# A change to a kernel

A Trainium2 kernel in raw Bass. Each change is traced through the code before it is run; then its result is given, and at the end why.

## The inputs

From the reference program:

~~~python
kernel_name = 'mk_adj_ffn_d4_adj_r2_a8bc15'
~~~

The reference program's inputs, by name, type and shape:

~~~text
x: float32 [1354, 128]
adj: float32 [1354, 1354]
L0_gnn_W1: float32 [64, 128]
L0_gnn_W2: float32 [64, 64]
L0_gnn_W3: float32 [64, 128]
L0_gnn_U1: float32 [2, 128, 128]
L0_gnn_U2: float32 [2, 128, 128]
L0_gnn_ln_g: float32 [128]
L0_gnn_ln_b: float32 [128]
L0_ffn_router_w: float32 [8, 128]
L0_ffn_w1: float32 [8, 128, 128]
L0_ffn_b1: float32 [8, 128]
L0_ffn_w2: float32 [8, 128, 128]
L0_ffn_b2: float32 [8, 128]
L1_gnn_W: float32 [128, 128]
L1_gnn_a: float32 [64, 1]
L1_gnn_gamma: float32 [128]
L1_gnn_beta: float32 [128]
L1_ffn_sW1: float32 [128, 128]
L1_ffn_sb1: float32 [128]
L1_ffn_sW2: float32 [128, 128]
L1_ffn_sb2: float32 [128]
L1_ffn_sW3: float32 [128, 128]
L1_ffn_sb3: float32 [128]
L1_ffn_eW1: float32 [4, 128, 128]
L1_ffn_eb1: float32 [4, 128]
L1_ffn_eW2: float32 [4, 128, 64]
L1_ffn_eb2: float32 [4, 64]
L1_ffn_eW3: float32 [4, 64, 128]
L1_ffn_eb3: float32 [4, 128]
L1_ffn_gW: float32 [128, 4]
L1_ffn_gb: float32 [4]
L2_gnn_W: float32 [128, 128]
L2_gnn_b: float32 [128]
L2_gnn_S: float32 [256]
L2_ffn_gamma: float32 [128]
L2_ffn_beta: float32 [128]
L2_ffn_Wr: float32 [128, 8]
L2_ffn_br: float32 [8]
L2_ffn_W1: float32 [8, 128, 256]
L2_ffn_b1: float32 [8, 256]
L2_ffn_W2: float32 [8, 256, 128]
L2_ffn_b2: float32 [8, 128]
L3_gnn_Wqkv: float32 [128, 384]
L3_gnn_bqkv: float32 [384]
L3_gnn_Wout: float32 [128, 128]
L3_gnn_bout: float32 [128]
L3_gnn_graph_bias: float32 [1, 1, 1]
L3_ffn_Wg: float32 [8, 128]
L3_ffn_bg: float32 [8]
L3_ffn_W1: float32 [8, 512, 128]
L3_ffn_b1: float32 [8, 512]
L3_ffn_W2: float32 [8, 128, 512]
L3_ffn_b2: float32 [8, 128]
~~~

## The kernel

This version passes the check below. Parts that the changes do not touch are left out, as marked.

~~~python
import math
from contextlib import ExitStack
import concourse.bass as bass
from concourse import mybir
F32 = mybir.dt.float32
ALU = mybir.AluOpType
ACT = mybir.ActivationFunctionType
AX = mybir.AxisListType
P = 128
N = 1354
T = (N + P - 1) // P
NP = T * P
BANK = 512
CHUNKS = [(0, 512), (512, 512), (1024, N - 1024)]
PCHUNKS = [(0, 512), (512, 512), (1024, NP - 1024)]
# ... lines 16 to 24 left out
class Core:
# ... lines 26 to 28 left out
        self.ps = ctx.enter_context(nc.psum_tensor("psum", [P, 8, BANK], F32))
        def sb(name, shape):
            return ctx.enter_context(nc.sbuf_tensor(name, shape, F32))
        self.x = sb("x", [P, T, P])
        self.n = sb("n", [P, T, P])
        self.nf = sb("nf", [P, NP])
# ... lines 35 to 39 left out
    def sems(self, *names):
        return [self.sem(n) for n in names]
# ... lines 42 to 45 left out
    def idle_products(self, pe, count, bank=7):
        for _ in range(count):
# ... lines 48 to 51 left out
class Chain:
    def __init__(self, nc, engine, sem):
        self.nc, self.engine, self.sem, self.count = nc, engine, sem, 0
# ... lines 55 to 57 left out
    def mark(self, ins):
        self.count += 1
        ins.then_inc(self.sem, 1)
def per_node(column):
    return column.unsqueeze(2).broadcast_to([P, T, P])
def over_tiles(row, width=P):
    return row.unsqueeze(1).broadcast_to([P, T, width])
# ... lines 65 to 81 left out
def turn_tiles(pe, core, src, turned, first_bank=0):
    nc = core.nc
    for g, (a, b) in enumerate(GROUPS):
        for t in range(a, b):
# ... lines 86 to 92 stand in the diff
    with ExitStack() as ctx:
        def sb(n, shape):
            return ctx.enter_context(nc.sbuf_tensor(f"{name}_{n}", shape, F32))
        centred, square = sb("centred", [P, by_dve, P]), sb("square", [P, T, P])
        total, neg_mean, sums, var, root, rstd, t1, shift = [sb(f"stat{i}", [P, T]) for i in range(8)]
        gain = sb("gain", [P, 2])
        (steps, mean_ready, squared, var_ready, root_ready, rstd_ready, scaled_dve, scaled_act, turned, nf_ready,
         loaded) = core.sems(*[f"{name}_{s}" for s in (
             "steps", "mean_ready", "squared", "var_ready", "root_ready", "rstd_ready", "scaled_dve",
             "scaled_act", "turned", "nf_ready", "affine")])
        with nc.Block() as block:
            @block.vector
            def _(dve):
                chain = Chain(nc, dve, steps)
                some = slice(0, by_dve)
# ... lines 108 to 110 left out
                rep = neg_mean[:, some].unsqueeze(2).broadcast_to([P, by_dve, P])
# ... lines 112 to 128 left out
                a, w = PCHUNKS[2]
                dve.wait_ge(turned, 3)
                if affine is None:
                    nc.vector.tensor_copy(core.nf[:, a:a + w], core.banks(2, 1, w)).then_inc(nf_ready, 1)
                else:
                    dve.wait_ge(loaded, 32)
                    nc.vector.tensor_scalar(core.nf[:, a:a + w], core.banks(2, 1, w), gain[:, 0:1], gain[:, 1:2],
                                            ALU.mult, ALU.add).then_inc(nf_ready, 1)
            @block.sync
            def _(sp):
                if affine is not None:
                    for i in range(2):
                        sp.dma_start(gain[:, i:i + 1], affine[i]).then_inc(loaded, 16)
                if prefetch is not None:
                    prefetch(sp)
            @block.scalar
            def _(act):
                nc.scalar.activation(root[:, 0:1], core.ident[:, 0:1], ACT.Sqrt).then_inc(squared, 1)
                act.wait_ge(squared, 1)
                act.wait_ge(mean_ready, 1)
                for t in range(by_dve, T):
                    nc.scalar.activation(square[:, t, :], core.x[:, t, :], ACT.Square, bias=neg_mean[:, t:t + 1],
# ... lines 151 to 156 stand in the diff
                        nc.scalar.activation(core.n[:, t, :], core.x[:, t, :], ACT.Identity, bias=shift[:, t:t + 1],
                                             scale=rstd[:, t:t + 1]).then_inc(scaled_act, 1)
                for g in range(2):
                    act.wait_ge(turned, g + 1)
                    a, w = PCHUNKS[g]
                    if affine is None:
                        nc.scalar.activation(core.nf[:, a:a + w], core.banks(g, 1, w), ACT.Copy).then_inc(nf_ready, 1)
                    else:
                        act.wait_ge(loaded, 32)
                        nc.scalar.activation(core.nf[:, a:a + w], core.banks(g, 1, w), ACT.Identity,
                                             bias=gain[:, 1:2], scale=gain[:, 0:1]).then_inc(nf_ready, 1)
# ... lines 168 to 173 stand in the diff
                        if t in scaled_by_dve:
                            pe.wait_ge(scaled_dve, done)
                        else:
                            pe.wait_ge(scaled_act, t + 1 - done)
                        mm = nc.tensor.transpose(core.ps[:, g, (t - a) * P:(t - a + 1) * P], core.n[:, t, :],
                                                 core.ident[:])
                    mm.then_inc(turned, 1)
# ... lines 181 to 187 left out
class Router:
    LOGITS, OUT = 7, 4
    def __init__(self, core, ctx, name, experts, wr, bias, b_out, comb, second_softmax, add_n, extra, feats):
        self.core, self.nc, self.experts, self.cols = core, core.nc, experts, experts + extra
        self.comb, self.second_softmax, self.add_n, self.extra, self.feats = comb, second_softmax, add_n, extra, feats
        def sb(n, shape):
            return ctx.enter_context(core.nc.sbuf_tensor(f"{name}_{n}", shape, F32))
# ... lines 195 to 199 left out
        (self.loaded, self.logits_made, self.steps, self.exp_in, self.exp_out, self.comb_ready, self.turned,
         self.combt_ready, self.biased, self.bias_added) = core.sems(
            *[f"{name}_{s}" for s in ("loaded", "logits", "rsteps", "exp_in", "exp_out", "comb_ready",
                                      "comb_turned", "combt_ready", "bias_out", "bias_added")])
        self.loads = [(self.w[:], wr), (self.bo[:], b_out)]
        if bias is not None:
            self.loads.append((self.brow[:], bias.partition_broadcast(P)))
    def load(self, sp):
        for dst, src in self.loads:
            sp.dma_start(dst, src).then_inc(self.loaded, 16)
    def logits(self, pe):
        pe.wait_ge(self.loaded, 16 * len(self.loads))
# ... lines 212 to 244 left out
        nc, core, comb, experts, cols = self.nc, self.core, self.comb, self.experts, self.cols
# ... lines 246 to 290 left out
def ffn_stage(core, name, affine, router_inputs, experts, parts, func, w1, b1, w2, comb, feats):
# ... lines 292 to 294 left out
    with ExitStack() as ctx:
        def sb(n, shape):
            return ctx.enter_context(nc.sbuf_tensor(f"{name}_{n}", shape, F32))
# ... lines 298 to 304 left out
        def load(sp):
# ... lines 306 to 311 left out
        with nc.Block() as block:
# ... lines 313 to 346 left out
            def _(act):
                act.wait_ge(b_in, 16)
                for e in range(experts):
                    if e >= 2:
                        act.wait_ge(y_made, 3 * (e - 1))
                    for c in range(parts):
                        for j, (a, w) in enumerate(PCHUNKS):
                            u = e * U + 3 * c + j
                            act.wait_ge(h_made, u + 1)
                            nc.scalar.activation(hid[:, e % 2, c, a:a + w], core.ps[:, HB + u % 4, 0:w], func,
                                                 bias=b1s[:, e, c:c + 1]).then_inc(h_kept, 1)
                    if e == 0:
                        router.exponentials(act)
                    if e == 1:
                        router.keep(act)
            @block.vector
            def _(dve):
                router.choose(dve)
                router.add_biases(dve)
                for e in range(experts):
                    for g, (a, b) in enumerate(GROUPS):
                        dve.wait_ge(y_made, 3 * e + g + 1)
                        if e >= 1:
                            dve.wait_ge(y_added, 3 * (e - 1) + g + 1)
                        else:
                            dve.wait_ge(router.comb_ready, 1)
                            dve.wait_ge(router.bias_added, g + 1)
                        for t in range(a, b):
                            add = nc.vector.scalar_tensor_tensor(
                                out=core.x[:, t, :], in0=core.ps[:, YB + g, (t - a) * P:(t - a + 1) * P],
                                scalar=comb[:, t, e:e + 1], in1=core.x[:, t, :], op0=ALU.mult, op1=ALU.add)
                        add.then_inc(y_added, 1)
def deep_ffn_stage(core, name, router_inputs, experts, w1, b1, w2, b2, w3, comb, feats):
    nc = core.nc
    with ExitStack() as ctx:
        def sb(n, shape):
            return ctx.enter_context(nc.sbuf_tensor(f"{name}_{n}", shape, F32))
# ... lines 384 to 387 left out
        loaded, h1_made, h1_kept, h2_made, h2_kept, y_made, y_added = core.sems(
            *[f"{name}_{s}" for s in ("loaded", "h1_made", "h1_kept", "h2_made", "h2_kept", "y_made", "y_added")])
        loads = [(w1s, w1), (w2s, w2), (w3s, w3), (b1s, b1), (b2s, b2)]
# ... lines 391 to 394 left out
        at = {le: 3 * i for i, le in enumerate(order)}
        def load(sp):
# ... lines 397 to 400 left out
        with nc.Block() as block:
            @block.tensor
            def _(pe):
                router.logits(pe)
                pe.wait_ge(loaded, 16 * len(loads))
                def free_bank(u):
                    if u >= 4:
                        layer, e = order[(u - 4) // 3]
# ... lines 409 to 446 left out
            def _(act):
                act.wait_ge(loaded, 16 * len(loads))
                for layer, e in order:
                    made, kept, b, h = (h1_made, h1_kept, b1s, h1) if layer == 1 else (h2_made, h2_kept, b2s, h2)
# ... lines 451 to 464 left out
            def _(dve):
                router.choose(dve)
                router.add_biases(dve)
                for e in range(experts):
                    for g, (a, b) in enumerate(GROUPS):
                        dve.wait_ge(y_made, 3 * e + g + 1)
                        if e >= 1:
                            dve.wait_ge(y_added, 3 * (e - 1) + g + 1)
                        else:
                            dve.wait_ge(router.comb_ready, 1)
                            dve.wait_ge(router.bias_added, g + 1)
                        for t in range(a, b):
                            add = nc.vector.scalar_tensor_tensor(
                                out=core.x[:, t, :], in0=core.ps[:, YB + g, (t - a) * P:(t - a + 1) * P],
                                scalar=comb[:, t, e:e + 1], in1=core.x[:, t, :], op0=ALU.mult, op1=ALU.add)
                        add.then_inc(y_added, 1)
# ... lines 481 to 485 left out
        self.heads, self.count = heads, heads * T
# ... lines 487 to 506 left out
class Mixing:
    TURN, OUT = 3, 6
    def __init__(self, core, ctx, name, items, values, width, out, out_width, source=None):
        nc = self.nc = core.nc
        self.core, self.items, self.values, self.width = core, items, values, width
        self.out, self.out_width = out, out_width
        if source is None:
            self.probs = ctx.enter_context(nc.sbuf_tensor(f"{name}_probs", [P, 2, NP], F32))
# ... lines 515 to 554 left out
def project_stage(core, name, feats, loads, by_feature, by_node):
    nc = core.nc
    loaded, made, kept, node_made, node_kept = core.sems(
        *[f"{name}_{s}" for s in ("loaded", "made", "kept", "node_made", "node_kept")])
    def load(sp):
        for dst, src in loads:
            sp.dma_start(dst, src).then_inc(loaded, 16)
    layernorm_stage(core, f"{name}_ln", None, load)
    with nc.Block() as block:
        @block.tensor
        def _(pe):
            pe.wait_ge(loaded, 16 * len(loads))
            for i, (out, w, scale, bias) in enumerate(by_feature):
                for j, (a, c) in enumerate(PCHUNKS):
                    if i:
                        pe.wait_ge(kept, 3 * (i - 1) + j + 1)
                    nc.tensor.matmul(core.ps[:, j, 0:c], w, feats[:, a:a + c], start=True, stop=True).then_inc(made, 1)
            for i, (out, w, bias) in enumerate(by_node):
                for g, (a, b) in enumerate(GROUPS):
                    if i:
                        pe.wait_ge(node_kept, 3 * (i - 1) + g + 1)
                    for t in range(a, b):
                        mm = nc.tensor.matmul(core.ps[:, 3 + g, (t - a) * P:(t - a + 1) * P],
                                              feats[:, t * P:(t + 1) * P], w, start=True, stop=True)
                    mm.then_inc(node_made, 1)
        @block.scalar
        def _(act):
            act.wait_ge(loaded, 16 * len(loads))
            for i, (out, w, scale, bias) in enumerate(by_feature):
                for j, (a, c) in enumerate(PCHUNKS):
                    act.wait_ge(made, 3 * i + j + 1)
                    if bias is None:
                        nc.scalar.activation(out[:, a:a + c], core.ps[:, j, 0:c], ACT.Copy, scale=scale).then_inc(kept, 1)
                    else:
                        nc.scalar.activation(out[:, a:a + c], core.ps[:, j, 0:c], ACT.Identity,
                                             bias=bias).then_inc(kept, 1)
        @block.vector
        def _(dve):
            dve.wait_ge(loaded, 16 * len(loads))
            for i, (out, w, bias) in enumerate(by_node):
                for g, (a, b) in enumerate(GROUPS):
                    dve.wait_ge(node_made, 3 * i + g + 1)
                    y = core.banks(3 + g, 1, (b - a) * P).rearrange("p (t c) -> p t c", c=P)
                    if bias is None:
                        nc.vector.tensor_copy(out[:, a:b, 0:P], y).then_inc(node_kept, 1)
                    else:
                        rep = bias.unsqueeze(1).broadcast_to([P, b - a, P])
                        nc.vector.tensor_tensor(out[:, a:b, 0:P], y, rep, ALU.add).then_inc(node_kept, 1)
def row_attention(core, h, layer, out):
    nc = core.nc
    name = f"g{layer}"
    heads, slope = (4, 0.2) if layer == 1 else (1, 0.01)
    unlinked, self_loops = (ALU.is_le, False) if layer == 1 else (ALU.is_equal, True)
    dh = P // heads
    items = [(t, hd) for t in range(T) for hd in range(heads)]
    masked_slots = 6 if heads > 1 else 3
    columns = heads > 1
    probs_slots, turned_slots, links_slots, value_bank = 2, 6 if columns else 2, 2, 6
    bend = slope / (1.0 - slope)
# ... lines 614 to 624 stand in the diff
        turned_probs = sb("turned_probs", [P, turned_slots, NP])
        row_max, neg_src, top, neg_max, sums, inv = [sb(n, [P, T * heads]) for n in (
            "row_max", "neg_src", "top", "neg_max", "sums", "inv")]
# ... lines 628 to 665 stand in the diff
                for t in range(2, T):
                    sp.wait_ge(mask_made, per_mask * (t - 1))
# ... lines 668 to 692 stand in the diff
                        mm = nc.tensor.matmul(core.ps[:, g, (t - a) * P:(t - a + 1) * P],
                                              core.nf[:, t * P:(t + 1) * P], w[:], start=True, stop=True)
                    mm.then_inc(node_made, 1)
# ... lines 696 to 702 stand in the diff
                        pe.wait_ge(kept, k - 1)
                    for j in range(T):
                        mm = nc.tensor.transpose(core.ps[:, 3 * (k % 2) + j // 4, (j % 4) * P:(j % 4 + 1) * P],
                                                 probs[:, k % probs_slots, j * P:(j + 1) * P], core.ident[:])
                    mm.then_inc(turned, 1)
                def mix(k):
                    t, hd = items[k]
                    if hd == 0 and t >= 2:
                        pe.wait_ge(taken, t - 1)
                    pe.wait_ge(kept, k + 1)
                    cols = slice(hd * dh, (hd + 1) * dh)
                    for j in range(T):
                        mm = nc.tensor.matmul(core.ps[:, value_bank + t % 2, cols],
                                              turned_probs[:, k % turned_slots, j * P:(j + 1) * P], ht[:, j, cols],
                                              start=(j == 0), stop=(j == T - 1))
                    mm.then_inc(mixed, 1)
                def mix_columns(t):
                    if t >= 1:
                        pe.wait_ge(raw_kept, t)
                    pe.wait_ge(kept, heads * (t + 1))
                    for j in range(T):
                        depth = P if j < T - 1 else N - j * P
                        for hd in range(heads):
                            rows = slice(hd * dh, (hd + 1) * dh)
                            nc.tensor.matmul(core.ps[rows, 6, 0:P], ht[0:depth, j, rows],
                                             turned_probs[0:depth, (t * heads + hd) % turned_slots, j * P:(j + 1) * P],
                                             start=(j == 0), stop=(j == T - 1))
                    pe.wait_ge(spread, t + 1)
                    nc.tensor.transpose(core.ps[:, 6, P:2 * P], inv_rep[:, t % 2, :], core.ident[:]).then_inc(mixed, 1)
                def turn_back(t):
                    pe.wait_ge(scaled_made, t + 1)
                    if t >= 1:
                        pe.wait_ge(taken, t)
                    nc.tensor.transpose(core.ps[:, 7, 0:P], scaled[:, t % 2, :], core.ident[:]).then_inc(back_turned, 1)
# ... lines 737 to 744 left out
                else:
                    for k in range(len(items) + 1):
                        if k < len(items):
                            turn(k)
                        if k >= 1:
# ... lines 750 to 769 stand in the diff
                    act.wait_ge(inv_made, t + 1)
                    if t >= 2:
                        act.wait_ge(mixed, t - 1)
                    nc.scalar.activation(inv_rep[:, t % 2, :].rearrange("p (h d) -> p h d", d=dh),
                                         inv[:, t * heads:(t + 1) * heads].unsqueeze(2).broadcast_to([P, heads, dh]),
                                         ACT.Copy).then_inc(spread, 1)
                def keep_raw(t):
                    act.wait_ge(mixed, t + 1)
                    if t >= 2:
                        act.wait_ge(scaled_made, t - 1)
                    nc.scalar.activation(raw[:, t % 2].rearrange("p i c -> p (i c)"), core.ps[:, 6, 0:2 * P],
                                         ACT.Copy).then_inc(raw_kept, 1)
                def take_back(t):
                    act.wait_ge(back_turned, t + 1)
                    nc.scalar.activation(out[:, t, :], core.ps[:, 7, 0:P], ACT.Copy).then_inc(taken, 1)
                for k in range(len(items) + (4 if columns else 1)):
                    if k < len(items):
                        t, hd = items[k]
                        act.wait_ge(rectified, k + 1)
                        act.wait_ge(shifted, t + 1)
                        if k >= probs_slots:
                            act.wait_ge(turned, k - probs_slots + 1)
                        nc.scalar.activation(probs[:, k % probs_slots, 0:N], masked[:, k % masked_slots, :], ACT.Exp,
                                             bias=neg_max[:, k:k + 1], scale=1.0 - slope,
                                             accum_out=sums[:, k:k + 1]).then_inc(exp_made, 1)
                    if 1 <= k <= len(items):
# ... lines 796 to 798 left out
                        nc.scalar.activation(turned_probs[:, (k - 1) % turned_slots, :],
                                             core.banks(3 * ((k - 1) % 2), 3, NP), ACT.Copy).then_inc(kept, 1)
# ... lines 801 to 803 left out
                        if k % heads == 1:
                            keep_raw(k // heads - 1)
                        if k % heads == 3:
                            take_back(k // heads - 1)
# ... lines 808 to 814 stand in the diff
                def make_mask(t):
                    dve.wait_ge(adj_in[t % 2], 16 * (t // 2 + 1))
                    if t >= 2:
                        dve.wait_ge(maxed, heads * (t - 1))
                    nc.vector.tensor_scalar(mask[:, t % 2, :], links[:, t % 2, :], 0.0, MASKED, unlinked,
                                            ALU.mult).then_inc(mask_made, 1)
                    if self_loops:
                        dve.wait_ge(cleared, 2)
                        dve.wait_ge(mask_made, 2 * t + 1)
                        nc.vector.tensor_tensor(mask[:, t % 2, t * P:(t + 1) * P], mask[:, t % 2, t * P:(t + 1) * P],
                                                other[:], ALU.mult).then_inc(mask_made, 1)
                def biggest(k):
                    t, hd = items[k]
# ... lines 828 to 835 stand in the diff
                    nc.vector.scalar_tensor_tensor(out=here, in0=dst[:, items[k][1], :], scalar=neg_src[:, k:k + 1],
                                                   in1=here, op0=ALU.max, op1=ALU.add).then_inc(rectified, 1)
                def shift(t):
                    ks = slice(t * heads, (t + 1) * heads)
                    dve.wait_ge(maxed, heads * (t + 1))
                    nc.vector.scalar_tensor_tensor(out=top[:, ks], in0=row_max[:, ks], scalar=1.0 / bend,
                                                   in1=neg_src[:, ks], op0=ALU.mult, op1=ALU.max).then_inc(top_made, 1)
                    dve.wait_ge(top_made, 2 * t + 1)
                    nc.vector.tensor_tensor(top[:, ks], top[:, ks], row_max[:, ks], ALU.add).then_inc(top_made, 1)
                    dve.wait_ge(top_made, 2 * t + 2)
                    nc.vector.tensor_scalar(neg_max[:, ks], top[:, ks], -(1.0 - slope), None,
                                            ALU.mult).then_inc(shifted, 1)
                def take_out(t):
                    ks = slice(t * heads, (t + 1) * heads)
                    dve.wait_ge(exp_made, heads * (t + 1))
# ... lines 851 to 853 left out
                    y = core.ps[:, value_bank + t % 2, 0:P].rearrange("p (h d) -> p h d", d=dh)
                    nc.vector.tensor_tensor(out[:, t, :].rearrange("p (h d) -> p h d", d=dh), y,
                                            inv[:, ks].unsqueeze(2).broadcast_to([P, heads, dh]),
                                            ALU.mult).then_inc(taken, 1)
                def invert(t):
                    ks = slice(t * heads, (t + 1) * heads)
                    dve.wait_ge(exp_made, heads * (t + 1))
                    nc.vector.reciprocal(inv[:, ks], sums[:, ks]).then_inc(inv_made, 1)
                def scale(t):
                    dve.wait_ge(raw_kept, t + 1)
                    if t >= 2:
                        dve.wait_ge(back_turned, t - 1)
                    nc.vector.tensor_tensor(scaled[:, t % 2, :], raw[:, t % 2, 0, :], raw[:, t % 2, 1, :],
# ... lines 867 to 884 stand in the diff
                    y = core.banks(g, 1, (b - a) * P).rearrange("p (t c) -> p t c", c=P)
                    if layer == 2:
                        rep = bias_rep[:].unsqueeze(1).broadcast_to([P, b - a, P])
                        ins = nc.vector.tensor_tensor(ht[:, a:b, :], y, rep, ALU.add)
                    else:
                        ins = nc.vector.tensor_copy(ht[:, a:b, :], y)
                    ins.then_inc(ht_kept, 1)
                for k in range(len(items) + 3):
                    if k < len(items):
                        t, hd = items[k]
                        if k + heads < len(items):
                            biggest(k + heads)
                            if hd == heads - 1:
# ... lines 898 to 908 left out
def gat_norm_stage(core, name, out, gain_dram, shift_dram):
    nc = core.nc
    with ExitStack() as ctx:
        def sb(n, shape):
            return ctx.enter_context(nc.sbuf_tensor(f"{name}_{n}", shape, F32))
        centred, square, stats = sb("centred", [P, T, P]), sb("square", [P, T, P]), sb("stats", [P, 6, T])
        gain, shift = sb("gain", [P, P]), sb("shift", [P, P])
        steps, loaded, var_ready, root_ready, n_ready = core.sems(
# ... lines 917 to 919 left out
            def _(sp):
                sp.dma_start(gain[:], gain_dram.partition_broadcast(P)).then_inc(loaded, 16)
                sp.dma_start(shift[:], shift_dram.partition_broadcast(P)).then_inc(loaded, 16)
            @block.scalar
            def _(act):
                act.wait_ge(var_ready, 1)
                nc.scalar.activation(stats[:, 3, :], stats[:, 2, :], ACT.Sqrt).then_inc(root_ready, 1)
            @block.vector
            def _(dve):
                chain = Chain(nc, dve, steps)
                normalise(chain, dve, out, out, centred[:], square[:], stats, var_ready, root_ready, n_ready)
                dve.wait_ge(n_ready, 1)
                dve.wait_ge(loaded, 32)
                chain.link(nc.vector.tensor_tensor(out, out, over_tiles(gain[:]), ALU.mult))
                chain.link(nc.vector.tensor_tensor(out, out, over_tiles(shift[:]), ALU.add))
                chain.link(nc.vector.tensor_tensor(core.x[:], core.x[:], out, ALU.add))
def gat_sigmoid_stage(core, name, out):
    nc = core.nc
    steps, exp_ready = core.sems(*[f"{name}_{s}" for s in ("steps", "exp_ready")])
    with nc.Block() as block:
        @block.vector
        def _(dve):
            chain = Chain(nc, dve, steps)
            dve.wait_ge(exp_ready, 1)
            chain.link(nc.vector.tensor_scalar(out, out, 1.0, None, ALU.add))
            chain.link(nc.vector.reciprocal(out, out))
            chain.link(nc.vector.tensor_tensor(core.x[:], core.x[:], out, ALU.add))
        @block.scalar
        def _(act):
            nc.scalar.activation(out, out, ACT.Exp, scale=-1.0).then_inc(exp_ready, 1)
# ... lines 950 to 964 left out
        self.at = {u: n for n, u in enumerate(self.order)}
# ... lines 966 to 972 left out
        return self.at[u] in self.by_act
    def kept_before(self, n, by):
        return len([m for m in by if m <= n])
def masked_attention(core, h):
    nc = core.nc
    name, heads = "g3", 4
    dh = P // heads
    last = N - (T - 1) * P
    scale = float(dh) ** -0.5
# ... lines 982 to 989 left out
    with ExitStack() as ctx:
        def sb(n, shape):
            return ctx.enter_context(nc.sbuf_tensor(f"{name}_{n}", shape, F32))
# ... lines 993 to 996 left out
        links, edge, bias = sb("links", [P, 3, NP]), sb("edge", [P, NP]), sb("bias", [P, 2, NP])
        masked, probs = sb("masked", [P, slots, N]), sb("probs", [P, slots, NP])
        turned_probs = sb("turned_probs", [P, turned_slots, blocks, P])
        neg_max, sums, inv = [sb(n, [P, T * heads]) for n in ("neg_max", "sums", "inv")]
# ... lines 1001 to 1009 left out
        loads = [(w[:], h["g3_w"].rearrange("p (c k) -> p c k", k=P)), (qk_bias[:, 0:1], b[0:P].unsqueeze(1)),
# ... lines 1011 to 1015 left out
        def load(sp):
# ... lines 1017 to 1024 left out
        with nc.Block() as block:
            @block.sync
            def _(sp):
                for t in range(3, T):
                    sp.wait_ge(bias_made, t - 2)
                    load_links(sp, t)
# ... lines 1031 to 1116 left out
            def _(act):
                act.wait_ge(loaded, 16 * len(loads))
                for j, (a, c) in enumerate(PCHUNKS):
                    act.wait_ge(made, j + 1)
                    nc.scalar.activation(kf[:, a:a + c], core.ps[:, 3 + j, 0:c], ACT.Identity,
                                         bias=qk_bias[:, 1:2]).then_inc(k_kept, 1)
                act.wait_ge(small, 2)
                for j, (a, c) in enumerate(PCHUNKS):
                    act.wait_ge(made, 3 + j + 1)
                    nc.scalar.activation(q[:, a:a + c], core.ps[:, j, 0:c], ACT.Identity, bias=nq_bias[:, 0:1],
                                         scale=-scale).then_inc(q_kept, 1)
                act.wait_ge(cleared, 1)
                for p in range(1, pairs + 3):
                    if p <= pairs:
                        for k in (2 * p - 2, 2 * p - 1):
# ... lines 1132 to 1135 left out
                            nc.scalar.activation(probs[:, k % slots, 0:N], masked[:, k % slots, :], ACT.Exp,
                                                 bias=neg_max[:, k:k + 1], scale=-1.0,
# ... lines 1138 to 1228 left out
        def sb(n, shape, dtype=F32):
            return ctx.enter_context(nc.sbuf_tensor(f"{name}_{n}", shape, dtype))
# ... lines 1231 to 1234 left out
        row_max, neg_max, zeros = sb("row_max", [P, T]), sb("neg_max", [P, T]), sb("zeros", [P, N])
        loaded, low_made, q_made, k_made, low_kept, q_parts, k_parts, rests, stacked, scored, maxed, negated, done = core.sems(
            *[f"{name}_{s}" for s in ("loaded", "low_made", "q_made", "k_made", "low_kept", "q_parts", "k_parts",
                                      "rests", "stacked", "scored", "maxed", "negated", "done")])
        with nc.Block() as block:
            @block.sync
            def _(sp):
                sp.dma_start(w1[:], w["w1"]).then_inc(loaded, 16)
                for i in range(2):
                    sp.dma_start(w2[:, i, :], w["w2"]).then_inc(loaded, 16)
                    sp.dma_start(w3[:, i, :], w["w3"]).then_inc(loaded, 16)
# ... lines 1246 to 1320 left out
        def sb(n, shape, dtype=F32):
            return ctx.enter_context(nc.sbuf_tensor(f"{name}_{n}", shape, dtype))
# ... lines 1323 to 1334 left out
            def _(sp):
                sp.dma_start(w1[:], w["w1"]).then_inc(loaded, 16)
                for i in range(2):
                    sp.dma_start(w2[:, i, :], w["w2"]).then_inc(loaded, 16)
                    sp.dma_start(w3[:, i, :], w["w3"]).then_inc(loaded, 16)
# ... lines 1340 to 1409 left out
def select_stage(core, name, step, probs, sums, cand, below, thr, kept_sum, run_pe, run_act, run_sp,
# ... lines 1411 to 1417 left out
    with ExitStack() as ctx:
        def sb(n, shape, dtype=F32):
            return ctx.enter_context(nc.sbuf_tensor(f"{name}_{n}", shape, dtype))
# ... lines 1421 to 1424 left out
        largest, keep, before = sb("largest", [P, T, 8]), sb("keep", [P, T, 8]), sb("before", [P, T, 9])
# ... lines 1426 to 1433 left out
        with nc.Block() as block:
            @block.sync
            def _(sp):
                run_sp(sp)
            @block.tensor
            def _(pe):
                run_pe(pe, probs_ready)
            @block.scalar
            def _(act):
                def halve(i):
                    act.wait_ge(middle_set, i + 1)
                    for n, t in enumerate(range(first_act, T)):
                        done = 2 * (i * BY_ACT + n)
                        nc.scalar.activation(below[:, t, 0:N], probs[:, t, 0:N], ACT.Relu, bias=neg_middle[:, t:t + 1],
                                             accum_out=relu_sum[:, t:t + 1]).then_inc(summed, 1)
                        if done:
                            act.wait_ge(summed, done)
                        nc.scalar.activation(junk, probs[:, t, 0:N], ACT.Sign, bias=neg_middle[:, t:t + 1],
                                             accum_out=sign_sum[:, t:t + 1]).then_inc(summed, 1)
                run_act(act, halvings, halve)
            @block.vector
            def _(dve):
# ... lines 1456 to 1556 left out
                for part, (a, b) in enumerate(SELECT_PARTS[step]):
# ... lines 1558 to 1561 left out
                    for r in range(rounds):
# ... lines 1563 to 1566 left out
                        if r + 1 < rounds:
                            for t in range(a, b):
                                ins = nc.vector.match_replace(cand[:, t, 0:8 * segments], ordered[:, t, eight],
# ... lines 1570 to 1613 left out
def propagation_layer(core, h):
    nc = core.nc
    TURN, OUT = 3, 6
    with ExitStack() as ctx:
        def sb(n, shape, stack=ctx):
            return stack.enter_context(nc.sbuf_tensor(f"g0_{n}", shape, F32))
        x1 = sb("x1", [P, T, P + 1])
        z = x1[:, :, 0:P]
        with ExitStack() as inner:
# ... lines 1623 to 1651 left out
            with ExitStack() as second:
# ... lines 1653 to 1672 left out
                def run_act(act, halvings, halve):
                    def take(t):
                        act.wait_ge(inv_made, t + 1)
                        act.wait_ge(mixed, t + 1)
                        nc.scalar.activation(xa[:, t, 0:P], core.ps[:, OUT + t % 2, 0:P], ACT.Copy,
                                             scale=inv[:, t:t + 1]).then_inc(taken, 1)
# ... lines 1679 to 1701 left out
            with ExitStack() as second:
# ... lines 1703 to 1721 left out
                def run_pe(pe, probs_ready):
# ... lines 1723 to 1738 left out
                    def turn_links(n):
                        made = (xf, x1)[n]
# ... lines 1741 to 1771 left out
                def run_act(act, halvings, halve):
# ... lines 1773 to 1796 left out
                    for t in range(T):
                        nc.scalar.activation(xf[:, t, 0:P], xf[:, t, 0:P], ACT.Copy,
                                             scale=inv_links[:, t:t + 1]).then_inc(xf_made, 1)
                    keep_links(0)
                    for t in range(T):
                        act.wait_ge(spread, T + t + 1)
                        nc.scalar.activation(x1[:, t, 0:P], core.ps[:, 3 + (T + t) % 2, 0:P], ACT.Copy,
                                             scale=inv_links[:, t:t + 1]).then_inc(spread_kept, 1)
# ... lines 1805 to 1838 left out
    loaded, cleared = core.sems("x_loaded", "x_cleared")
    with nc.Block() as block:
        @block.vector
        def _(dve):
            nc.vector.memset(core.x[:, T - 1, :], 0.0).then_inc(cleared, 1)
        @block.sync
        def _(sp):
            full = (T - 1) * P
            sp.dma_start(core.x[:, 0:T - 1, :], x[0:full, :].rearrange("(t p) d -> p t d", p=P)).then_inc(loaded, 16)
            sp.dma_start(core.ident[:], identity).then_inc(loaded, 16)
            sp.wait_ge(cleared, 1)
            sp.dma_start(core.x[0:N - full, T - 1, :], x[full:N, :]).then_inc(loaded, 16)
            sp.wait_ge(loaded, 48)
# ... lines 1852 to 1856 left out
        def _(sp):
            full = (T - 1) * P
            sp.dma_start(out[0:full, :].rearrange("(t p) d -> p t d", p=P), core.x[:, 0:T - 1, :]).then_inc(stored, 16)
            sp.dma_start(out[full:N, :], core.x[0:N - full, T - 1, :]).then_inc(stored, 16)
            sp.wait_ge(stored, 32)
def program(nc, h, out, only=None):
    with ExitStack() as ctx:
        core = Core(nc, ctx)
# ... lines 1865 to 1893 left out
        if run("f3"):
            router = ("r3", 8, h["f3_wr"], h["f3_br"], h["f3_b2"], comb, False, False, 0, core.nf)
            ffn_stage(core, "f3", None, router, 8, 4, ACT.Relu, h["f3_w1"], h["f3_b1"], h["f3_w2"], comb, core.nf)
        store_stage(core, out)
def kernel(**inputs):
    import numpy as np
    import concourse.bacc as bacc
    from concourse.bass_utils import run_bass_kernel_spmd
    i = {k: np.asarray(v) for k, v in inputs.items()}
    adj = np.zeros((NP, NP), np.float32)
    adj[0:N, 0:N] = i["adj"]
    adj[N:, 0] = 1.0
    def hidden_bias(b):
        return b.reshape(b.shape[0], -1, P).transpose(2, 0, 1)
    def second(w):
        return w.reshape(w.shape[0], -1, P, w.shape[2]).transpose(0, 2, 1, 3)
    ew2 = np.zeros((4, P, P), np.float32)
    ew2[:, :, 0:64] = i["L1_ffn_eW2"]
    ew3 = np.zeros((4, P, P), np.float32)
    ew3[:, 0:64, :] = i["L1_ffn_eW3"]
    eb2 = np.zeros((4, P), np.float32)
# ... lines 1915 to 1920 stand in the diff
        "adj": adj,
        "adj_t": adj.reshape(T, P, T, P).transpose(0, 3, 2, 1),
        "g0_w1": i["L0_gnn_W1"].T, "g0_w2": i["L0_gnn_W2"].T, "g0_w3": i["L0_gnn_W3"].T,
        "g0_u1": i["L0_gnn_U1"].transpose(0, 2, 1), "g0_u2": i["L0_gnn_U2"].transpose(0, 2, 1),
# ... lines 1925 to 1931 stand in the diff
        "f1_w3": five(ew3, i["L1_ffn_sW3"]),
# ... lines 1933 to 1939 stand in the diff
        "g3_w": i["L3_gnn_Wqkv"], "g3_b": i["L3_gnn_bqkv"], "g3_wo": i["L3_gnn_Wout"],
        "g3_bo": i["L3_gnn_bout"], "g3_gb": i["L3_gnn_graph_bias"].reshape(1),
        "f3_wr": i["L3_ffn_Wg"].T, "f3_br": i["L3_ffn_bg"], "f3_w1": i["L3_ffn_W1"].transpose(0, 2, 1),
        "f3_b1": hidden_bias(i["L3_ffn_b1"]), "f3_w2": second(i["L3_ffn_W2"].transpose(0, 2, 1)),
        "f3_b2": i["L3_ffn_b2"],
    }
    a = {f"in_{k}": np.ascontiguousarray(v) for k, v in a.items()}
    nc = bacc.Bacc("TRN2", target_bir_lowering=False, num_devices=1)
    h = {k[3:]: nc.dram_tensor(k, v.shape, F32, kind="ExternalInput").ap() for k, v in a.items()}
# ... lines 1949 to 1952 left out
~~~

## The check

Each version is built for the chip and then run in the instruction-level simulator with its race detector on. The run must end, and the outputs must be finite and agree with the reference within bounds. A version can fail by a data race, a semaphore race, a deadlock, NaN or inf, wrong values, a read of memory that it has not written, or a refusal by the build. The simulator fills memory that was never written with NaN and refuses most reads of bytes that still belong to an earlier tile.

## Change 1, to the kernel above

~~~diff
--- before.py
+++ after.py
@@ -86,7 +86,7 @@
             mm = nc.tensor.transpose(core.ps[:, first_bank + g, (t - a) * P:(t - a + 1) * P],
                                      src[:, t, :], core.ident[:])
         mm.then_inc(turned, 1)
-def layernorm_stage(core, name, affine=None, prefetch=None):
+def layernorm_stage(core, name, affine=None, prefetch=None, first_products=None, first_copies=None):
     nc = core.nc
     by_dve = 5
     scaled_by_dve = {0, 1, 2, 4, 5, 6, 8, 9}
@@ -151,6 +151,8 @@
                                          accum_out=sums[:, t:t + 1]).then_inc(squared, 1)
                 act.wait_ge(var_ready, 1)
                 nc.scalar.activation(root[:], var[:], ACT.Sqrt).then_inc(root_ready, 1)
+                if first_copies is not None:
+                    first_copies(act)
                 act.wait_ge(rstd_ready, 1)
                 for t in range(T):
                     if t not in scaled_by_dve:
@@ -168,6 +170,8 @@
             @block.tensor
             def _(pe):
                 core.idle_products(pe, 6)
+                if first_products is not None:
+                    first_products(pe)
                 for g, (a, b) in enumerate(GROUPS):
                     for t in range(a, b):
                         done = len([i for i in scaled_by_dve if i <= t])
@@ -614,11 +618,12 @@
     with ExitStack() as ctx:
         def sb(n, shape):
             return ctx.enter_context(nc.sbuf_tensor(f"{name}_{n}", shape, F32))
-        w = sb("w", [P, P])
-        src_w, dst_col, dst_w = sb("src_w", [P, heads]), sb("dst_col", [P, 1]), sb("dst_w", [P, P])
-        bias_col, bias_rep = sb("bias_col", [P, 1]), sb("bias_rep", [P, P])
-        hf, ht = sb("hf", [P, NP]), sb("ht", [P, T, P])
-        dst, dst_low = sb("dst", [P, heads, N]), sb("dst_low", [P, heads, N])
+        w, wt = sb("w", [P, P]), sb("wt", [P, P])
+        sides = sb("sides", [P, heads + P])
+        dst_w, src_w = sb("dst_w", [P, heads, P]), sb("src_w", [P, heads + 1])
+        bias_cols, bias_rep = sb("bias_cols", [P, P]), sb("bias_rep", [P, P])
+        ht = sb("ht", [P, T, P])
+        dst = sb("dst", [P, heads, N])
         links, mask = sb("links", [P, links_slots, NP]), sb("mask", [P, 2, NP])
         masked = sb("masked", [P, masked_slots, N])
         probs = sb("probs", [P, probs_slots, NP])
@@ -628,38 +633,46 @@
         other = sb("other", [P, P]) if self_loops else None
         if columns:
             inv_rep, raw, scaled = sb("inv_rep", [P, 2, P]), sb("raw", [P, 2, 2, P]), sb("scaled", [P, 2, P])
-        (loaded, made, node_made, src_made, hf_kept, ht_kept, src_kept, dst_w_ready, dst_made, dst_kept, low_kept, adj_in0,
+        (loaded, node_made, src_made, ht_kept, src_kept, sides_made, sides_kept, dst_made, dst_kept, adj_in0,
          adj_in1, mask_made, maxed, top_made, shifted, rectified, exp_made, turned, kept, mixed, inv_made,
          taken, cleared) = core.sems(*[f"{name}_{s}" for s in (
-             "loaded", "made", "node_made", "src_made", "hf_kept", "ht_kept", "src_kept", "dst_w_ready", "dst_made",
-             "dst_kept", "low_kept", "adj_in0", "adj_in1", "mask_made", "maxed", "top_made", "shifted", "rectified", "exp_made",
+             "loaded", "node_made", "src_made", "ht_kept", "src_kept", "sides_made", "sides_kept", "dst_made",
+             "dst_kept", "adj_in0", "adj_in1", "mask_made", "maxed", "top_made", "shifted", "rectified", "exp_made",
              "turned", "kept", "mixed", "inv_made", "taken", "cleared")])
         adj_in = [adj_in0, adj_in1]
-        src_cleared, spread, raw_kept, scaled_made, back_turned = core.sems(*[f"{name}_{s}" for s in (
-            "src_cleared", "spread", "raw_kept", "scaled_made", "back_turned")])
-        a_src, a_dst = (h["g1_a"][0:dh], h["g1_a"][dh:2 * dh]) if layer == 1 else (h["g2_s"][0:P], h["g2_s"][P:2 * P])
-        loads = [(w[:], h[f"{name}_w"])]
-        for i in range(heads):
-            rows = slice(i * dh, (i + 1) * dh)
-            loads.append((src_w[rows, i:i + 1], a_src.unsqueeze(1)))
-            loads.append((dst_col[rows, :], a_dst.unsqueeze(1)))
+        spread, raw_kept, scaled_made, back_turned = core.sems(*[f"{name}_{s}" for s in (
+            "spread", "raw_kept", "scaled_made", "back_turned")])
+        loads = [(wt[:], h[f"{name}_wt"]), (sides[:], h[f"{name}_sides"]), (w[:], h[f"{name}_w"])]
         if layer == 2:
-            loads.append((bias_col[:], h["g2_b"].unsqueeze(1)))
+            loads.append((bias_cols[:], h["g2_b_cols"]))
             loads.append((bias_rep[:], h["g2_b"].partition_broadcast(P)))
         per_mask = 2 if self_loops else 1
         def load_links(sp, t):
             sp.dma_start(links[:, t % 2, :], h["adj"][t * P:(t + 1) * P, :]).then_inc(adj_in[t % 2], 16)
         def load(sp):
-            sp.wait_ge(src_cleared, 1)
             for dest, source in loads:
                 sp.dma_start(dest, source).then_inc(loaded, 16)
             for t in range(2):
                 load_links(sp, t)
-        with nc.Block() as block:
-            @block.vector
-            def _(dve):
-                nc.vector.memset(src_w[:], 0.0).then_inc(src_cleared, 1)
-        layernorm_stage(core, f"{name}_ln", None, load)
+        def side_products(pe):
+            pe.wait_ge(loaded, 16 * len(loads))
+            for i in range(heads):
+                rows = slice(i * dh, (i + 1) * dh)
+                nc.tensor.matmul(core.ps[:, 5, i * P:(i + 1) * P], wt[rows, :], sides[rows, heads:heads + P], start=True,
+                                 stop=True).then_inc(sides_made, 1)
+            mm = nc.tensor.matmul(core.ps[:, 6, 0:heads], wt[:], sides[:, 0:heads], start=True, stop=True)
+            if layer == 2:
+                mm = nc.tensor.matmul(core.ps[:, 6, heads:heads + 1], bias_cols[:], sides[:, 0:1], start=True, stop=False)
+                mm = nc.tensor.matmul(core.ps[:, 6, heads:heads + 1], bias_cols[:], sides[:, 1:2], start=False, stop=True)
+            mm.then_inc(sides_made, 1)
+        def side_copies(act):
+            act.wait_ge(sides_made, heads)
+            nc.scalar.activation(dst_w[:].rearrange("p h d -> p (h d)"), core.ps[:, 5, 0:heads * P],
+                                 ACT.Copy).then_inc(sides_kept, 1)
+            act.wait_ge(sides_made, heads + 1)
+            columns_made = heads + (layer == 2)
+            nc.scalar.activation(src_w[:, 0:columns_made], core.ps[:, 6, 0:columns_made], ACT.Copy).then_inc(sides_kept, 1)
+        layernorm_stage(core, f"{name}_ln", None, load, side_products, side_copies)
         with nc.Block() as block:
             @block.sync
             def _(sp):
@@ -668,25 +681,18 @@
                     load_links(sp, t)
             @block.tensor
             def _(pe):
-                pe.wait_ge(loaded, 16 * len(loads))
-                for j, (a, c) in enumerate(PCHUNKS):
-                    nc.tensor.matmul(core.ps[:, j, 0:c], w[:], core.nf[:, a:a + c], start=True,
-                                     stop=True).then_inc(made, 1)
-                pe.wait_ge(dst_w_ready, 1)
+                pe.wait_ge(sides_kept, 2)
                 for i in range(heads):
-                    rows = slice(i * dh, (i + 1) * dh)
                     for j, (a, c) in enumerate(CHUNKS):
                         u = 3 * i + j
-                        if i == 0:
-                            pe.wait_ge(hf_kept, j + 1)
                         if u >= 4:
                             pe.wait_ge(dst_kept, u - 3)
-                        nc.tensor.matmul(core.ps[:, 3 + u % 4, 0:c], dst_w[rows, :], hf[rows, a:a + c], start=True,
+                        nc.tensor.matmul(core.ps[:, 3 + u % 4, 0:c], dst_w[:, i, :], core.nf[:, a:a + c], start=True,
                                          stop=True).then_inc(dst_made, 1)
                     if i == 0:
                         for t in range(T):
-                            mm = nc.tensor.matmul(core.ps[:, 7, t * heads:(t + 1) * heads], hf[:, t * P:(t + 1) * P],
-                                                  src_w[:], start=True, stop=True)
+                            mm = nc.tensor.matmul(core.ps[:, 7, t * heads:(t + 1) * heads],
+                                                  core.nf[:, t * P:(t + 1) * P], src_w[:, 0:heads], start=True, stop=True)
                         mm.then_inc(src_made, 1)
                 for g, (a, b) in enumerate(GROUPS):
                     for t in range(a, b):
@@ -696,7 +702,6 @@
                 pe.wait_ge(ht_kept, 3)
                 pe.wait_ge(src_kept, 1)
                 pe.wait_ge(dst_kept, 3 * heads)
-                pe.wait_ge(low_kept, 3 * heads)
                 def turn(k):
                     pe.wait_ge(exp_made, k + 1)
                     if k >= 2:
@@ -750,20 +755,10 @@
                             mix(k - 1)
             @block.scalar
             def _(act):
-                act.wait_ge(loaded, 16 * len(loads))
-                for j, (a, c) in enumerate(PCHUNKS):
-                    act.wait_ge(made, j + 1)
-                    if layer == 2:
-                        ins = nc.scalar.activation(hf[:, a:a + c], core.ps[:, j, 0:c], ACT.Identity, bias=bias_col[:, 0:1])
-                    else:
-                        ins = nc.scalar.activation(hf[:, a:a + c], core.ps[:, j, 0:c], ACT.Copy)
-                    ins.then_inc(hf_kept, 1)
                 for i in range(heads):
                     for j, (a, c) in enumerate(CHUNKS):
                         u = 3 * i + j
                         act.wait_ge(dst_made, u + 1)
-                        nc.scalar.activation(dst_low[:, i, a:a + c], core.ps[:, 3 + u % 4, 0:c], ACT.Copy,
-                                             scale=bend).then_inc(low_kept, 1)
                         nc.scalar.activation(dst[:, i, a:a + c], core.ps[:, 3 + u % 4, 0:c], ACT.Copy).then_inc(dst_kept, 1)
                 act.wait_ge(cleared, 1)
                 def spread_inv(t):
@@ -808,7 +803,6 @@
             @block.vector
             def _(dve):
                 dve.wait_ge(loaded, 16 * len(loads))
-                nc.vector.tensor_copy(dst_w[:], dst_col[:, 0:1].broadcast_to([P, P])).then_inc(dst_w_ready, 1)
                 nc.vector.memset(probs[:, :, N:NP], 0.0).then_inc(cleared, 1)
                 if self_loops:
                     nc.vector.tensor_scalar(other[:], core.ident[:], -1.0, 1.0, ALU.mult, ALU.add).then_inc(cleared, 1)
@@ -828,8 +822,8 @@
                     dve.wait_ge(mask_made, per_mask * (t + 1))
                     if k >= masked_slots:
                         dve.wait_ge(exp_made, k - masked_slots + 1)
-                    nc.vector.tensor_tensor_reduce(masked[:, k % masked_slots, :], dst_low[:, hd, :], mask[:, t % 2, 0:N],
-                                                   1.0, -3e38, ALU.add, ALU.max, row_max[:, k:k + 1]).then_inc(maxed, 1)
+                    nc.vector.tensor_tensor_reduce(masked[:, k % masked_slots, :], dst[:, hd, :], mask[:, t % 2, 0:N],
+                                                   bend, -3e38, ALU.add, ALU.max, row_max[:, k:k + 1]).then_inc(maxed, 1)
                 def rectify(k):
                     here = masked[:, k % masked_slots, :]
                     dve.wait_ge(maxed, k + 1)
@@ -867,18 +861,22 @@
                                             ALU.mult).then_inc(scaled_made, 1)
                 make_mask(0)
                 make_mask(1)
-                dve.wait_ge(low_kept, 3)
+                dve.wait_ge(dst_kept, 3)
                 biggest(0)
                 dve.wait_ge(src_made, 1)
-                nc.vector.tensor_scalar(neg_src[:], core.ps[:, 7, 0:T * heads], -1.0, None, ALU.mult).then_inc(src_kept, 1)
+                if layer == 1:
+                    ins = nc.vector.tensor_scalar(neg_src[:], core.ps[:, 7, 0:T * heads], -1.0, None, ALU.mult)
+                else:
+                    dve.wait_ge(sides_kept, 2)
+                    ins = nc.vector.tensor_scalar(neg_src[:], core.ps[:, 7, 0:T * heads], src_w[:, heads:heads + 1], -1.0,
+                                                  ALU.add, ALU.mult)
+                ins.then_inc(src_kept, 1)
                 dve.wait_ge(src_kept, 1)
                 for j in range(1, heads):
-                    dve.wait_ge(low_kept, 3 * (j + 1))
+                    dve.wait_ge(dst_kept, 3 * (j + 1))
                     biggest(j)
-                    dve.wait_ge(dst_kept, 3 * j)
                     rectify(j - 1)
                 shift(0)
-                dve.wait_ge(dst_kept, 3 * heads)
                 rectify(heads - 1)
                 for g, (a, b) in enumerate(GROUPS):
                     dve.wait_ge(node_made, g + 1)
@@ -1915,6 +1913,12 @@
     eb2[:, 0:64] = i["L1_ffn_eb2"]
     def five(experts, shared):
         return np.concatenate([experts, shared[None]]).transpose(1, 0, 2)
+    dh = i["L1_gnn_a"].shape[0] // 2
+    g1_sides = np.zeros((P, 4 + P), np.float32)
+    for n in range(4):
+        g1_sides[n * dh:(n + 1) * dh, n] = i["L1_gnn_a"][0:dh, 0]
+        g1_sides[n * dh:(n + 1) * dh, 4:] = i["L1_gnn_a"][dh:, 0:1]
+    g2_sides = np.concatenate([i["L2_gnn_S"][0:P, None], np.repeat(i["L2_gnn_S"][P:, None], P, 1)], 1)
     a = {
         "x": i["x"],
         "identity": np.eye(P, dtype=np.float32),
@@ -1925,7 +1929,7 @@
         "g0_gain": i["L0_gnn_ln_g"], "g0_shift": i["L0_gnn_ln_b"],
         "f0_wr": i["L0_ffn_router_w"].T, "f0_w1": i["L0_ffn_w1"], "f0_b1": hidden_bias(i["L0_ffn_b1"]),
         "f0_w2": second(i["L0_ffn_w2"]), "f0_b2": i["L0_ffn_b2"],
-        "g1_w": i["L1_gnn_W"], "g1_a": i["L1_gnn_a"][:, 0], "g1_gain": i["L1_gnn_gamma"],
+        "g1_w": i["L1_gnn_W"], "g1_wt": i["L1_gnn_W"].T, "g1_sides": g1_sides, "g1_gain": i["L1_gnn_gamma"],
         "g1_shift": i["L1_gnn_beta"],
         "f1_wr": i["L1_ffn_gW"], "f1_br": i["L1_ffn_gb"],
         "f1_w1": five(i["L1_ffn_eW1"], i["L1_ffn_sW1"]), "f1_w2": five(ew2, i["L1_ffn_sW2"]),
@@ -1933,7 +1937,8 @@
         "f1_b1": np.concatenate([i["L1_ffn_eb1"], i["L1_ffn_sb1"][None]]).T,
         "f1_b2": np.concatenate([eb2, i["L1_ffn_sb2"][None]]).T,
         "f1_b3": np.concatenate([i["L1_ffn_eb3"], i["L1_ffn_sb3"][None]]),
-        "g2_w": i["L2_gnn_W"].T, "g2_b": i["L2_gnn_b"], "g2_s": i["L2_gnn_S"],
+        "g2_w": i["L2_gnn_W"].T, "g2_b": i["L2_gnn_b"], "g2_wt": i["L2_gnn_W"],
+        "g2_b_cols": np.repeat(i["L2_gnn_b"][:, None], P, 1), "g2_sides": g2_sides,
         "f2_gamma": i["L2_ffn_gamma"][:, None], "f2_beta": i["L2_ffn_beta"][:, None],
         "f2_wr": i["L2_ffn_Wr"], "f2_br": i["L2_ffn_br"], "f2_w1": i["L2_ffn_W1"],
         "f2_b1": hidden_bias(i["L2_ffn_b1"]), "f2_w2": second(i["L2_ffn_W2"]), "f2_b2": i["L2_ffn_b2"],
~~~

### Trace

1. The diff, hunk by hunk.
- `layernorm_stage` gains `first_products` and `first_copies`. The first runs on PE after `idle_products`, the second on ACT after the root.
- Buffers: `hf`, `dst_low`, `dst_col` and `bias_col` go. `wt`, `sides`, `bias_cols`, a `[P, heads, P]` `dst_w` and a `[P, heads + 1]` `src_w` arrive.
- Semaphores: `made`, `hf_kept`, `dst_w_ready`, `low_kept` and `src_cleared` go; `sides_made` and `sides_kept` arrive. The memset block of `src_w` goes.
- `side_products` writes banks 5 and 6, and `side_copies` reads them.
- Main PE: the `hf` products go. The dst products read `core.nf` into banks 3 to 6, the src products go to bank 7.
- Main ACT keeps `dst` only. DVE scales by `bend` inside `tensor_tensor_reduce`, and `neg_src` takes a bias scalar on layer 2.
- Host: new `wt`, `sides` and `g2_b_cols`.

2. Does the hoisted PE work wait on something that comes later? `pe.wait_ge(loaded, 16 * len(loads))` asks for 48 on layer 1 and 80 on layer 2. SP runs `prefetch(sp)` in the same block, with `affine` None and the `src_cleared` wait removed along with its memset. The DMAs therefore go out at once. ACT signals `root_ready` before `first_copies`, so DVE can make `rstd` while ACT waits for PE. PE reaches `scaled_dve` only after its side products, and these need only DMAs. There is no cycle.

3. Counts on layer 1, heads = 4, dh = 32. Products i = 0..3 raise `sides_made` to 4, and the bank 6 product raises it to 5. ACT waits for 4, copies `core.ps[:, 5, 0:512]`, waits for 5, then copies bank 6 columns 0:4. On layer 2 the values are 1 and 2, and the last increment follows both bias products. The Trainium skill's TensorE page says matmuls complete in program order, so the last increment covers its predecessors. ACT reads bank 5 while PE may write bank 6, which is a different bank. The transposes that follow take banks 0 to 2, and `idle_products` took bank 7.

4. Accumulation flags in bank 6, layer 2. Column 0 is one closed group. Column 1 begins with `start=True` and ends with `start=False`. The second group's start clears bits of the bank but no data, and column 0 receives no further product. Column 1's bit stays set between its two products, so the sum accumulates.

5. Row tiles in bank 5. The four layer 1 products use `wt[rows, :]` and `sides[rows, heads:heads + P]` with rows 0:32, 32:64, 64:96, 96:128. All write 128 partitions of bank 5, at columns 0:128, 128:256, 256:384, 384:512, with nothing between them but the queue. The Trainium skill's PSUM page says two TensorE writes from different row tiles of one tiling mode into one bank × quadrant raise a collision. The removed dst products also used row tiles, but at a head's change went from bank 5 (u = 2) to bank 6 (u = 3). This is a real hazard on silicon. Whether the simulator's detector treats it as one is not visible here: the four writes are on one engine, touch disjoint columns, and their starts and ends are in program order. The suspicion stays open as a possible B.

6. Who writes the operands of the main block? `dst_w` and `src_w` are written by ACT, and PE waits for `sides_kept` 2. `w` came in under the `loaded` wait that PE already made in the norm block. DVE repeats its own `loaded` wait before `bias_rep`. `core.nf` is written in the norm block, and the earlier version likewise read it in the next block. Its full `NP` columns come from `PCHUNKS`. On layer 1, column 4 of `src_w` is never written; `src_w[:, 0:heads]` does not touch it and the bias branch is layer 2 only.

7. Dst loop. u = 0..3 use banks 3, 4, 5, 6. u = 4 waits `dst_kept` 1 and rewrites bank 3, and u = 11 waits 8 and rewrites bank 6. ACT's single copy of unit u now carries the increment, so the removed `low_kept` guarded nothing that remains. Before `turn(0)`, PE waits for `ht_kept` 3, `src_kept` 1 and `dst_kept` 12 (3 on layer 2), so banks 0 to 7 are drained. The removed `hf` chunks were the earlier users of banks 0 to 2, and `node_made` now writes them first.

8. DVE start. `biggest(0)` waits `dst_kept` 3. For j = 1, 2, 3 the waits are 6, 9, 12, ahead of `biggest(j)` and `rectify(j - 1)`. `rectify(3)` reads head 3, covered by 12. On layer 2 the loop is empty and `rectify(0)` is covered by 3. `rectify` writes `masked`, not `dst`, so `dst` stays intact for later tiles.

9. Scale semantics. With 1.0 replaced by `bend`, either reading is possible: `bend*dst + mask` or `bend*(dst + mask)`. `bend` is 0.25, then about 0.0101. A linked entry has mask 0, so both readings give `bend*dst`. An unlinked entry becomes `MASKED` or a fraction of it. `MASKED`'s definition is not printed; a value large in the usual way stays far below the rest even at one hundredth.

10. Algebra. With `wt` as K × M = out × in, `wt.T @ sides` gives W·a per head, and the zero entries of `g1_sides` keep the heads apart in the full-K src product. `dst_w[:, i, :]` has equal columns, so its product with `nf` repeats dst on every partition. On layer 2, `w` is `L2_gnn_W.T`, so `wt` is `L2_gnn_W`, consistent. The dst bias b·S_dst is dropped from `dst` and added to the source through the second bias product. Moving a constant c from d to s turns `max(d, -s)` into the same value minus c, and `bend*d` shifts by a constant too. Softmax and the `neg_max` bound follow both shifts. `(ps + c) * -1` matches `ALU.add, ALU.mult`.

11. Legality and space. The new scalar pointer `src_w[:, 1:2]` is a `[P, 1]` SBUF operand beside one PSUM tensor input, covered by `sides_kept` 2. The outputs are fp32. On layer 1 the removed `hf` and `dst_low` free 5632 + 21664 bytes per partition; the additions are about 3 KiB. On layer 2 the removal is 5632 + 5416, also more than is added. `g1_sides` is `[128, 132]` and `g2_sides` is `[128, 129]`, matching `sides`.

12. Weighing. Values, counts and first writes hold. The riskiest new access is the set of four row-tiled writes into bank 5. Its readers are closed by `act.wait_ge(sides_made, heads)`, and only the mutual order of the writes rests on the PE queue. The forecast is a pass, with a bank conflict as the main alternative and the unseen `MASKED` a smaller one.

Verdict before the run: it passes the check (chance of passing: 77 in 100).

### Result

The version failed with a data race.

~~~text
PsumBankConflict: PSUM bank conflict (core 0): PE WRITE(psum) and the earlier PE WRITE(psum) both use PSUM bank 5, partitions 0-31, and nothing orders them: the earlier instruction is PE instruction #1258 and engine PE is only synchronized with PE instructions through #1251. PSUM collision: two Tensor Engine matmuls from different row tiles (stationary operands at SBUF partitions 0 and 32, tiling mode 32x128) write the same PSUM bank quadrant (partitions 0-127 and 0-127) without ordering. The PE array runs different row tiles of one tiling mode concurrently; on trn2 this is NRT error 1004 (PSUM_COLLISION) at 4 or more fp32 columns per matmul and silently wrong sums at 1-2 columns.
Prior Instruction I-4024 :  PE Matmult wait:S[g1_loaded]>=48 out=[dt.float32@psum_set+2560:[[4096, 128], [1, 128]]] in=[dt.float32@g1_sides_set+4:[[132, 32], [1, 128]], dt.float32@g1_wt_set:[[128, 32], [1, 128]]] start_tensor_calc=True stop_tensor_calc=True tile_size=(32, 128) tile_position=(0, 0)  update:S[g1_sides_made]++1
Current Instruction I-4025 :  PE Matmult out=[dt.float32@psum_set+2688:[[4096, 128], [1, 128]]] in=[dt.float32@g1_sides_set+4228:[[132, 32], [1, 128]], dt.float32@g1_wt_set+4096:[[128, 32], [1, 128]]] start_tensor_calc=True stop_tensor_calc=True tile_size=(32, 128) tile_position=(32, 0)  update:S[g1_sides_made]++1
~~~

## Trying a fix

Step 5 names this fault: I-4024 and I-4025 are heads 0 and 1 of `side_products`, at psum offsets 2560 and 2688 in bank 5, row tiles (0, 0) and (32, 0). Each must wait for its predecessor's completion; `sides_made` already counts that, so banks and the copy can stay.

~~~diff
--- before.py
+++ after.py
@@ -659,4 +659,6 @@
             for i in range(heads):
                 rows = slice(i * dh, (i + 1) * dh)
+                if i:
+                    pe.wait_ge(sides_made, i)
                 nc.tensor.matmul(core.ps[:, 5, i * P:(i + 1) * P], wt[rows, :], sides[rows, heads:heads + P], start=True,
                                  stop=True).then_inc(sides_made, 1)
~~~

Product i now starts only after i completions on `sides_made`, so no two row tiles write bank 5 together. The counts ACT waits for stay 4 and 5, and no product waits on its own or a later increment. Layer 2 has one full-height product and gains no wait. The main dst products are full-height now. What remains is a fault hidden behind this one, chiefly the `bend` scale with the unseen `MASKED`. Chance of passing: 86 in 100.

The patched version passed the check.

The run confirms that waiting on `sides_made` between the layer 1 products removes the bank 5 fault, and the check found no second fault behind it; it was not run on a chip. The patch cures the fault. It gives up the overlap of the four row tiles. Full-height products, with each head's part of `sides` zero outside its rows, would be another place to mend. The `bend` scale passed only as part of the whole version; no run tested that hunk alone.

## Why change 1 failed

Matmuls from different row tiles of one tiling mode must not write the same PSUM bank × quadrant with nothing ordering them. The rule is in the Trainium skill's PSUM page, and the check applies it. Before the change, the four units in a row around a head's change used four different banks, and `pe.wait_ge(dst_kept, u - 3)` held back a bank's reuse, by a later head, until ACT had copied it. A chip would be harmed: at 128 columns the page gives error 1004 (not run on a chip).

The trace in hindsight. Step 5 found the exact place and quoted the rule, then left it open: "the four writes are on one engine, touch disjoint columns, and their starts and ends are in program order". Both points were already answered. The PSUM page names different row tiles of one tiling mode in one bank × quadrant as a collision at 4 or more columns, and here there are 128. The TensorE page has row tiles run concurrently, even though starts and ends keep program order.

Step 5 also explained the old row-tiled products only by the move from bank 5 to bank 6. It did not ask what guarded a bank's reuse by a later head: u = 4 (head 1) returns to bank 3, last written at u = 0 (head 0), behind a wait for ACT's copy. The loop in `side_products` had no such wait; the patched version has one on `sides_made`.

Step 12 therefore ranked a fault certain from the code below a pass. The semaphore counts in steps 3, 7 and 8 and the byte sizes in step 11 recount correctly.

To carry over. When a change packs several matmuls with K < 128 whose operands start at different partitions (0, 32, 64, 96), list the output bank of each: two row tiles of one tiling mode in one bank × quadrant need a real wait or an explicit drain between them, and neither disjoint columns nor PE queue order replaces it.
